# A change to a kernel

A Trainium2 kernel in Tile for eight cores. Each change is traced through the code before it is run; then its result is given, and at the end why.

## The inputs

From the reference program:

~~~python
kernel_name = 'mk_macaron_d1_jaxref_r4_e671de'
_drawn_inputs = setup_float32
def setup_float32(seed: int=0):
    np.random.seed(seed)
    _w = jnp.asarray
    def _L0_attn_setup():
        import jax, jax.numpy as jnp
        import numpy as np
        EMB, HEADS = (256, 16)
        S = EMB // HEADS
        key = jax.random.key(0)
        ks = jax.random.split(key, 7)
        b, t = (2, 512)
        sc = 0.02
        return {'x': jax.random.normal(ks[0], (b, t, EMB), jnp.float32), 'W_down': jax.random.normal(ks[1], (EMB, EMB), jnp.float32) * sc, 'tokeys': jax.random.normal(ks[2], (HEADS, S, S), jnp.float32) * sc, 'toqueries': jax.random.normal(ks[3], (HEADS, S, S), jnp.float32) * sc, 'tovalues': jax.random.normal(ks[4], (HEADS, S, S), jnp.float32) * sc, 'W_unify': jax.random.normal(ks[5], (EMB, EMB), jnp.float32) * sc, 'b_unify': jax.random.normal(ks[6], (EMB,), jnp.float32) * sc}
    _L0_attn_in = _L0_attn_setup()
    def _L0_ffn_setup():
        import jax, jax.numpy as jnp
        import numpy as np
        E = 8
        C = 320
        D = 256
        H = 1024
        B, S = (4, 512)
        key = jax.random.key(0)
        ks = jax.random.split(key, 12)
        sc = 0.02
        return {'input': jax.random.normal(ks[0], (B, S, D), jnp.float32), 'router_w': jax.random.normal(ks[1], (D, E), jnp.float32) * sc, 'router_b': jnp.zeros((E,), jnp.float32), 'w1': jax.random.normal(ks[2], (E, D, H), jnp.float32) * sc, 'b1': jnp.zeros((E, H), jnp.float32), 'w2': jax.random.normal(ks[3], (E, H, D), jnp.float32) * sc, 'b2': jnp.zeros((E, D), jnp.float32), 'ow1': jax.random.normal(ks[4], (D, H), jnp.float32) * sc, 'ob1': jnp.zeros((H,), jnp.float32), 'ow2': jax.random.normal(ks[5], (H, D), jnp.float32) * sc, 'ob2': jnp.zeros((D,), jnp.float32)}
    _L0_ffn_in = _L0_ffn_setup()
    _d = {'L0_attn_x': _L0_attn_in['x'], 'L0_attn_W_down': _L0_attn_in['W_down'], 'L0_attn_tokeys': _L0_attn_in['tokeys'], 'L0_attn_toqueries': _L0_attn_in['toqueries'], 'L0_attn_tovalues': _L0_attn_in['tovalues'], 'L0_attn_W_unify': _L0_attn_in['W_unify'], 'L0_attn_b_unify': _L0_attn_in['b_unify'], 'L0_ffn_router_w': _L0_ffn_in['router_w'], 'L0_ffn_router_b': _L0_ffn_in['router_b'], 'L0_ffn_w1': _L0_ffn_in['w1'], 'L0_ffn_b1': _L0_ffn_in['b1'], 'L0_ffn_w2': _L0_ffn_in['w2'], 'L0_ffn_b2': _L0_ffn_in['b2'], 'L0_ffn_ow1': _L0_ffn_in['ow1'], 'L0_ffn_ob1': _L0_ffn_in['ob1'], 'L0_ffn_ow2': _L0_ffn_in['ow2'], 'L0_ffn_ob2': _L0_ffn_in['ob2']}
    _x0 = _d['L0_attn_x']
    _d['L0_attn_x'] = jax.random.normal(jax.random.fold_in(jax.random.key(0), 1), (8, 1024, 256), dtype=_x0.dtype)
    del _x0
    return _d
def setup_float32(seed=0):
    import zlib
    import numpy as np
    out = dict(_drawn_inputs(seed))
    spreads = {'L0_ffn_router_b': (0.0, 0.1),
     'L0_ffn_b1': (0.0, 0.285),
     'L0_ffn_b2': (0.0, 0.1),
     'L0_ffn_ob1': (0.0, 0.1),
     'L0_ffn_ob2': (0.0, 0.1)}
    factors = {'L0_attn_W_down': 8.0,
     'L0_attn_tokeys': 8.0,
     'L0_attn_toqueries': 8.0,
     'L0_attn_tovalues': 8.0,
     'L0_attn_W_unify': 8.0,
     'L0_attn_b_unify': 7.205}
    for name, (base, spread) in spreads.items():
        noise = np.random.default_rng([zlib.crc32(name.encode()), seed]).standard_normal(out[name].shape)
        drawn = base * np.exp(spread * noise) if base else spread * noise
        out[name] = jnp.asarray(drawn.astype(out[name].dtype))
    for name, factor in factors.items():
        out[name] = (out[name] * factor).astype(out[name].dtype)
    return out
def setup_inputs():
    return {k: jnp.asarray(v).astype(jnp.bfloat16) for k, v in setup_float32(0).items()}
~~~

## The kernel

This version passes the check below. Parts that the changes do not touch are left out, as marked.

~~~python
import contextlib
from concourse import mybir
import concourse.bass as bass
from concourse.masks import make_identity, make_upper_triangular
from concourse.kernels.custom_comms.mesh import (
    tile_mesh_allgather_device,
    tile_mesh_alltoall_device,
    tile_mesh_reducescatter_device,
)
F32 = mybir.dt.float32
BF = mybir.dt.bfloat16
U32 = mybir.dt.uint32
I32 = mybir.dt.int32
AF = mybir.ActivationFunctionType
ALU = mybir.AluOpType
AX = mybir.AxisListType
ET = mybir.EngineType
GROUPS = [list(range(8))]
CAP = 320
YS = 384
PIECES = ((0, 3), (192, 2))
BIG = 100000.0
CORES = ("core_a", "core_b", "hbm")
ORDER = [7, 0, 1, 2, 3, 4, 5, 6]
EARLY1, LATE1 = [0, 1, 2, 3, 4, 5, 6], [7]
ROUNDS2, LATE2 = [[0, 1, 2, 3, 4]], [5, 6, 7]
FORCE_LATE = -1
FORCE_BAD = -1
def input_shard_spec():
    return {
        "L0_attn_x": (None, CORES, None),
        "L0_attn_W_down": (None, CORES),
        "L0_attn_tokeys": (CORES, None, None),
        "L0_attn_toqueries": (CORES, None, None),
        "L0_attn_tovalues": (CORES, None, None),
    }
def kernel(tc, ins, outs):
# ... lines 38 to 40 left out
    V, G, A, T, SY = nc.vector, nc.gpsimd, nc.scalar, nc.tensor, nc.sync
    es = contextlib.ExitStack()
    with es:
        sb = es.enter_context(tc.sbuf_pool(name="sb", bufs=1))
        wk = es.enter_context(tc.sbuf_pool(name="wk", bufs=2))
        pp = es.enter_context(tc.sbuf_pool(name="pp", bufs=3))
        dr = es.enter_context(tc.tile_pool(name="dr", bufs=1, space=bass.MemoryType.DRAM))
        psS = es.enter_context(tc.psum_pool(name="psS", bufs=2))
        psO = es.enter_context(tc.psum_pool(name="psO", bufs=1))
        psB = es.enter_context(tc.psum_pool(name="psB", bufs=3))
        es.enter_context(tc.manual_schedule())
        xt = sb.tile([128, 8, 256], BF, name="xt")
        for b0 in (6, 0, 2, 4):
            SY.dma_start(out=xt[:, b0 : b0 + 2, :], in_=x[b0 : b0 + 2, :, :].rearrange("b p f -> p b f"))
        rw = sb.tile([128, 2, 8], BF, name="rw")
        A.dma_start(out=rw[:], in_=ins["L0_ffn_router_w"][:, :].rearrange("(k p) e -> p k e", p=128))
        rb = sb.tile([128, 8], BF, name="rb")
        A.dma_start(out=rb[:], in_=ins["L0_ffn_router_b"][:].partition_broadcast(128))
        bT = sb.tile([72, 128], BF, name="bT")
        A.dma_start(out=bT[0:8, :], in_=ins["L0_ffn_ob1"][:].rearrange("(m p) -> m p", p=128))
        A.dma_start(out=bT[8:72, :], in_=ins["L0_ffn_b1"][:, :].rearrange("e (m p) -> (e m) p", p=128))
        ow1 = sb.tile([128, 2, 1024], BF, name="ow1")
        SY.dma_start(out=ow1[:], in_=ins["L0_ffn_ow1"][:, :].rearrange("(k p) h -> p k h", p=128))
        wd = sb.tile([128, 2, 32], BF, name="wd")
        A.dma_start(out=wd[:], in_=ins["L0_attn_W_down"][:, :].rearrange("(k p) c -> p k c", p=128))
        tqk = sb.tile([16, 3, 2, 16], BF, name="tqk")
        for t, nm in enumerate(("L0_attn_toqueries", "L0_attn_tokeys", "L0_attn_tovalues")):
            A.dma_start(out=tqk[:, t, :, :], in_=ins[nm][:, :, :].rearrange("h i k -> i h k"))
        ob2 = sb.tile([128, 256], BF, name="ob2")
        ow2 = sb.tile([128, 8, 256], BF, name="ow2")
        SY.dma_start(out=ow2[:], in_=ins["L0_ffn_ow2"][:, :].rearrange("(m p) f -> p m f", p=128))
        SY.dma_start(out=ob2[:], in_=ins["L0_ffn_ob2"][:].partition_broadcast(128))
        zero = sb.tile([128, 1280], BF, name="zero")
        G.memset(zero[:], 0.0)
        def make_contrib(tag, q=None):
            c = dr.tile([8 * CAP, 256], BF, name="contrib" + tag)
            cv = c[:].rearrange("(g a p) f -> g p a f", p=128, a=5)
            for g in range(4):
                (q or SY).dma_start(out=cv[g], in_=zero[:].rearrange("p (a f) -> p a f", f=256))
            return c
        contrib1 = make_contrib("1")
        bu = sb.tile([128, 256], BF, name="bu")
        SY.dma_start(out=bu[:], in_=ins["L0_attn_b_unify"][:].partition_broadcast(128))
        pid_s = SY.partition_id()
        w1 = sb.tile([128, 2, 1024], BF, name="w1")
        SY.dma_start(out=w1[:], in_=ins["L0_ffn_w1"][bass.ds(pid_s, 1), :, :].rearrange("o (k p) h -> p (o k) h", p=128))
        w2 = sb.tile([128, 8, 256], BF, name="w2")
        SY.dma_start(out=w2[:], in_=ins["L0_ffn_w2"][bass.ds(pid_s, 1), :, :].rearrange("o (m p) f -> p (o m) f", p=128))
        b2 = sb.tile([128, 256], BF, name="b2")
        SY.dma_start(out=b2[:], in_=ins["L0_ffn_b2"][bass.ds(pid_s, 1), :].rearrange("o f -> (o f)").partition_broadcast(128))
        wu = sb.tile([128, 2, 256], BF, name="wu")
        for r in range(8):
            SY.dma_start(out=wu[16 * r : 16 * r + 16, :, :], in_=ins["L0_attn_W_unify"][32 * r : 32 * r + 32, :].rearrange("(h i) f -> i h f", h=2))
        mhalf = sb.tile([128, 8], F32, name="mhalf")
        V.memset(mhalf[:], -0.5)
        warm = sb.tile([128, 8], F32, name="warm")
        A.activation(warm[:], mhalf[:], AF.Exp)
        idf = sb.tile([128, 128], F32, name="idf")
        make_identity(nc, idf[:])
        idb = sb.tile([128, 128], BF, name="idb")
        V.tensor_copy(idb[:], idf[:])
        trf = sb.tile([128, 128], F32, name="trf")
        make_upper_triangular(nc, trf[:], val=1.0, diag=True)
        trb = sb.tile([128, 128], BF, name="trb")
        V.tensor_copy(trb[:], trf[:])
        onesb = sb.tile([128, 1], BF, name="onesb")
        V.memset(onesb[:], 1.0)
        onesf = sb.tile([128, 128], F32, name="onesf")
        V.memset(onesf[:], 1.0)
        m1 = sb.tile([64, 8, 8], F32, name="m1")
        G.memset(m1[:], 1.0)
        G.affine_select(out=m1[:], in_=m1[:], pattern=[[-8, 8], [0, 8]], base=0, channel_multiplier=1, compare_op=ALU.is_ge, fill=0.0)
        G.affine_select(out=m1[:], in_=m1[:], pattern=[[8, 8], [1, 8]], base=0, channel_multiplier=-1, compare_op=ALU.is_gt, fill=0.0)
        pid = V.partition_id()
        v16 = sb.tile([64, 16], F32, name="v16")
        V.memset(v16[:, 0:8], 1.0)
        V.memset(v16[:, 8:16], 0.0)
        lt = sb.tile([64, 8], F32, name="lt")
        V.tensor_copy(lt[:], v16[:, bass.ds(8 - pid, 8)])
        wtie = sb.tile([128, 8, 8], F32, name="wtie")
        eoffc = sb.tile([128, 8, 8], F32, name="eoffc")
        eoffy = sb.tile([128, 8, 8], F32, name="eoffy")
# ... lines 123 to 126 left out
        bigt = sb.tile([128, 8, 8], F32, name="bigt")
        G.memset(bigt[:], BIG)
        lm = {}
        for tag, first in (("1", LATE1[0]), ("2", LATE2[0])):
            lm[tag] = sb.tile([64, 8], F32, name="lm" + tag)
            V.tensor_reduce(out=lm[tag][:, 0:1], in_=idf[0:64, 0:64].rearrange("p (e b) -> p e b", e=8)[:, :, first:8], axis=AX.XY, op=ALU.add)
        oh1 = sb.tile([128, 8, 8], BF, name="oh1")
        oh2 = sb.tile([128, 8, 8], BF, name="oh2")
        G.memset(oh2[:], 0.0)
        gmx = sb.tile([128, 8, 2, 1], F32, name="gmx")
        gmn = sb.tile([128, 8, 2, 1], F32, name="gmn")
        G.memset(gmx[:], 1.0)
        G.memset(gmn[:], 1.0)
        vas = []
        for i in range(2):
            va = sb.tile([128, 8, 2, 32], BF, name="va%d" % i)
            G.memset(va[:], 1.0)
            vas.append(va)
        bias = sb.tile([128, 72], F32, name="bias")
        bown = sb.tile([128, 8], F32, name="bown")
        ob2h = sb.tile([128, 256], F32, name="ob2h")
        b2h = sb.tile([128, 256], F32, name="b2h")
        xn = sb.tile([128, 8, 256], BF, name="xn")
        xnT = sb.tile([128, 2, 8, 128], BF, name="xnT")
        z1 = sb.tile([128, 8, 256], BF, name="z1")
        x1 = sb.tile([128, 8, 256], F32, name="x1")
        x1u = sb.tile([128, 8, 256], F32, name="x1u")
        x2 = sb.tile([128, 8, 256], F32, name="x2")
        xn2 = sb.tile([128, 8, 256], BF, name="xn2")
        xn2T = sb.tile([128, 2, 8, 128], BF, name="xn2T")
        z2 = sb.tile([128, 8, 256], BF, name="z2")
        wq = sb.tile([128, 2, 2, 64], BF, name="wq")
        wkk = sb.tile([128, 2, 2, 64], BF, name="wkk")
        wv = sb.tile([128, 2, 2, 16], BF, name="wv")
        tasks = []
        now = [0]
        phase = ["head"]
        done = set()
        def spawn(prio, gen, delay=0):
            tasks.append([prio, gen, now[0] + delay])
        def start(prio, gen):
            _, delay = next(gen)
            spawn(prio, gen, delay)
        def run(s, credit):
            now[0] = s
            tasks.sort(key=lambda t: t[0])
            n = 0
            while n < len(tasks):
                t = tasks[n]
                while credit > 0 and t[2] <= s:
                    try:
                        cost, delay = next(t[1])
# ... lines 179 to 183 left out
                n += 1
            tasks[:] = [t for t in tasks if t[1] is not None]
            return credit
        def until(cond):
            while not cond():
                yield 0, 1
        held_banks = [0]
        def grab(most=2):
            yield from until(lambda: held_banks[0] < most)
            held_banks[0] += 1
        def drop():
            held_banks[0] -= 1
        def drain(gen):
            for _ in gen:
                pass
        def ln_stats(tiles, src):
            n = len(tiles)
            st = wk.tile([128, n, 6], F32, name="st%d" % n, bufs=4)
            mv = wk.tile([128, n, 2], F32, name="mv%d" % n, bufs=4)
            for j, b in enumerate(tiles):
                V.bn_stats(st[:, j, :], src(b))
                V.bn_aggr(mv[:, j, :], st[:, j, :])
            rs = wk.tile([128, n], F32, name="rs%d" % n, bufs=4)
            G.tensor_scalar(rs[:], mv[:, :, 1], 1e-5, None, op0=ALU.add)
            G.tensor_tensor(out=rs[:], in0=rs[:], in1=mhalf[:, 0:n], op=ALU.pow)
            return lambda j, b, dst: V.tensor_scalar(dst, src(b), mv[:, j, 0:1], rs[:, j : j + 1], op0=ALU.subtract, op1=ALU.mult)
        def front():
            pairs = ([6, 7], [0, 1], [2, 3], [4, 5])
            mvs, rss, nms, pts = [], [], [], []
            def stats(n):
                st = wk.tile([128, 2, 6], F32, name="st2", bufs=4)
                mv = wk.tile([128, 2, 2], F32, name="mv2", bufs=4)
                for j, b in enumerate(pairs[n]):
                    V.bn_stats(st[:, j, :], xt[:, b, :])
                for j, b in enumerate(pairs[n]):
                    V.bn_aggr(mv[:, j, :], st[:, j, :])
                rs = wk.tile([128, 2], F32, name="rs2", bufs=4)
                G.tensor_scalar(rs[:], mv[:, :, 1], 1e-5, None, op0=ALU.add)
                G.tensor_tensor(out=rs[:], in0=rs[:], in1=mhalf[:, 0:2], op=ALU.pow)
                mvs.append(mv)
                rss.append(rs)
            def norms(n):
                mv, rs, (b0, b1) = mvs[n], rss[n], pairs[n]
                nm = wk.tile([128, 1], F32, name="nm2", bufs=4)
                V.scalar_tensor_tensor(out=nm[:], in0=mv[:, 0, 0:1], scalar=-1.0, in1=rs[:, 0:1], op0=ALU.mult, op1=ALU.mult)
                A.activation(xn[:, b0, :], xt[:, b0, :], AF.Identity, bias=nm[:], scale=rs[:, 0:1])
                V.tensor_scalar(xn[:, b1, :], xt[:, b1, :], mv[:, 1, 0:1], rs[:, 1:2], op0=ALU.subtract, op1=ALU.mult)
            def flip(n):
                b0 = pairs[n][0]
                p = psB.tile([128, 2, 2, 128], BF, name="ptx", tag="m")
                for j, b in enumerate(pairs[n]):
                    for k in range(2):
                        T.transpose(p[:, k, j, :], xn[:, b, k * 128 : (k + 1) * 128], idb[:])
                V.tensor_copy(xnT[:, :, b0 : b0 + 2, :], p[:])
                done.update(("xn", b) for b in pairs[n])
# ... lines 239 to 251 left out
        def route(tiles, xnT, oh):
            n = len(tiles)
            pl = psB.tile([128, 8, 8], F32, name="pl", tag="m")
# ... lines 255 to 257 left out
            lg = wk.tile([128, n, 8], F32, name="lg%d" % n)
            V.tensor_tensor(out=lg[:], in0=pl[:, 0:n, :], in1=rb[:].unsqueeze(1).to_broadcast([128, n, 8]), op=ALU.add)
            mx = wk.tile([128, n], F32, name="mx%d" % n)
# ... lines 261 to 267 left out
        def positions(tag, oh, late, lmask, res, with_bad=False, idx=True, after_idc=None):
            mine = wk.tile([64, 2], F32, name="mine")
            pc = psB.tile([64, 2], F32, name="pc", tag="m")
            T.matmul(pc[:, 0:1], oh[:].rearrange("p e b -> p (e b)"), onesb[:], start=True, stop=True)
            if with_bad:
                bd = wk.tile([128, 8, 2, 1], F32, name="bd")
                V.tensor_scalar(bd[:], gmn[:], 1e-25, None, op0=ALU.is_lt)
                V.scalar_tensor_tensor(out=bd[:], in0=gmx[:], scalar=1e30, in1=bd[:], op0=ALU.is_gt, op1=ALU.add)
                bs = wk.tile([128, 1], F32, name="bs")
# ... lines 277 to 282 left out
            every = wk.tile([64, 8, 2], F32, name="every")
# ... lines 284 to 291 left out
            j1 = wk.tile([64, 8], F32, name="j1")
            V.tensor_tensor(out=j1[:], in0=ev, in1=lt[:], op=ALU.mult)
            part = wk.tile([64, 1], F32, name="part")
            V.tensor_reduce(out=part[:], in_=j1[:], axis=AX.X, op=ALU.add)
            tot = wk.tile([64, 1], F32, name="tot")
            V.tensor_reduce(out=tot[:], in_=ev, axis=AX.X, op=ALU.add)
            rhs = wk.tile([64, 64], F32, name="rhs")
            V.tensor_scalar(rhs[:], idf[0:64, 0:64], part[:], None, op0=ALU.mult)
            V.scalar_tensor_tensor(out=rhs[:], in0=m1[:].rearrange("p e b -> p (e b)"), scalar=tot[:], in1=rhs[:], op0=ALU.mult, op1=ALU.add)
            yield from until(lambda: held_banks[0] < 2)
            pr = psB.tile([128, 8, 8], F32, name="pr", tag="m")
            prf = pr[:].rearrange("p e b -> p (e b)")
            T.matmul(prf, trb[:], oh[:].rearrange("p e b -> p (e b)"), start=True, stop=False)
            if late:
                pg = psB.tile([64, 16], F32, name="pg", tag="m")
                pf = pg
                T.matmul(pf[:, 0:1], m1[:].rearrange("p e b -> p (e b)"), tot[:], start=True, stop=True)
            T.matmul(prf, onesf[0:64, :], rhs[:], start=False, stop=True)
            if late:
                nl = len(late)
                fr = wk.tile([64, 2], F32, name="fr")
                V.tensor_reduce(out=fr[:, 1:2], in_=every[:, :, 1], axis=AX.X, op=ALU.add)
                V.scalar_tensor_tensor(out=fr[:, 0:1], in0=tot[:], scalar=0.5, in1=lmask, op0=ALU.is_gt, op1=ALU.mult)
                V.scalar_tensor_tensor(out=fr[:, 0:1], in0=pf[:, 0:1], scalar=float(CAP) - 0.5, in1=fr[:, 0:1], op0=ALU.is_lt, op1=ALU.mult)
                T.matmul(pg[0:1, 8:10], onesf[0:64, 0:1], fr[:], start=True, stop=True)
                mk = sb.tile([128, 8, nl], F32, name="mk" + tag)
                V.scalar_tensor_tensor(out=mk[:], in0=pr[:, :, late[0] : late[0] + nl], scalar=float(CAP) + 0.5,
                                       in1=oh[:, :, late[0] : late[0] + nl], op0=ALU.is_le, op1=ALU.mult)
            if idx:
                u = wk.tile([128, 8, 8], F32, name="u")
                V.scalar_tensor_tensor(out=u[:], in0=pr[:], scalar=float(CAP) + 0.5, in1=bigt[:], op0=ALU.is_gt, op1=ALU.mult)
                V.tensor_tensor(out=u[:], in0=u[:], in1=pr[:], op=ALU.add)
                w = wk.tile([128, 8, 8], F32, name="w")
                V.tensor_scalar(w[:], pr[:], 192.5, 64.0, op0=ALU.is_gt, op1=ALU.mult)
                d = wk.tile([128, 8, 8], F32, name="d")
                def index(nm, eo):
                    ix = sb.tile([128, 8], U32, name=nm + tag)
                    V.tensor_tensor(out=d[:], in0=u[:], in1=eo[:], op=ALU.add)
                    V.tensor_tensor(out=d[:], in0=d[:], in1=oh[:], op=ALU.mult)
                    df = wk.tile([128, 8], F32, name="df")
                    V.tensor_reduce(out=df[:], in_=d[:].rearrange("p e b -> p b e"), axis=AX.X, op=ALU.add)
                    V.tensor_copy(ix[:], df[:])
                    res[nm] = ix
                index("idc", eoffc)
                if after_idc:
                    after_idc()
            if late:
                fl = sb.tile([1, 16], I32, name="fl" + tag)
# ... lines 340 to 342 left out
            if idx:
                V.tensor_tensor(out=u[:], in0=u[:], in1=w[:], op=ALU.add)
                index("idy", eoffy)
            done.add(("pos", tag))
            yield 320, 0
        def act_free():
            return phase[0] != "attention"
        def relu(dst, src, bcol, act):
            if act:
                A.activation(dst, src, AF.Relu, bias=bcol)
            else:
                V.tensor_scalar(dst, src, bcol, 0.0, op0=ALU.add, op1=ALU.max)
        def overflow(tiles, xnT, z, mark=None):
            n, b0 = len(tiles), tiles[0]
            hT = wk.tile([128, 8, n * 128], BF, name="hTo%d" % n, bufs=3 if n == 1 else 1)
            per = 4 if n == 1 else 1
            for m0 in range(0, 8, per):
                yield from grab()
                ph = psB.tile([128, per, n * 128], F32, name="pho", tag="m")
                for mi in range(per):
                    m = m0 + mi
                    for k in range(2):
                        T.matmul(ph[:, mi, :], ow1[:, k, m * 128 : (m + 1) * 128], xnT[:, k, b0 : b0 + n, :].rearrange("p b t -> p (b t)"), start=(k == 0), stop=(k == 1))
                    if per > 1 and mi == 1:
                        yield 512, 0
                for mi in range(per):
                    m = m0 + mi
                    relu(hT[:, m, :], ph[:, mi, :], bias[:, m : m + 1], act_free() and (m % 2 == 0 or phase[0] == "head"))
                drop()
                yield (512 if n == 1 else 256 * n), 0
            if n == 1:
                yield 0, 1
            for j, b in enumerate(tiles):
                yield from grab()
                py = psB.tile([128, 256], F32, name="pyo", tag="m")
                for m in range(8):
                    T.matmul(py[:], hT[:, m, j * 128 : (j + 1) * 128], ow2[:, m, :], start=(m == 0), stop=(m == 7))
                    if m % 2 and m < 7:
                        yield 512, 0
                V.scalar_tensor_tensor(out=z[:, b, :], in0=py[:], scalar=0.5, in1=ob2h[:], op0=ALU.mult, op1=ALU.add)
                drop()
                if mark:
                    done.add((mark, b))
                yield 512, 0
        def dispatch(tag, tiles, contrib, res, xn, z, zmark, after):
            prev = []
            for n, b in enumerate(tiles):
                si = G.indirect_dma_start(
                    out=contrib[:], out_offset=bass.IndirectOffsetOnAxis(ap=res["idc"][:, b : b + 1], axis=0),
                    in_=xn[:, b, :], in_offset=None, bounds_check=8 * CAP - 1, oob_is_err=False)
                for q in prev:
                    tc.declare_no_dep(si.ins, q, reason="the ranks of distinct tokens are distinct rows")
                prev.append(si.ins)
                if n == 3:
                    yield 0, 1
                    yield from until(lambda: "ln0" in done)
            yield from until(lambda: "ag0" in done)
            if tag == "1":
                V.tensor_scalar(b2h[:], b2[:], 0.5, None, op0=ALU.mult)
            cv = contrib[:].rearrange("(s q) f -> s q f", s=8)
            yall = dr.tile([8 * YS, 256], BF, name="yall" + tag)
            yv = yall[:].rearrange("(r q) f -> r q f", r=8)
            def scatter_sum(n):
                q0, na = PIECES[n]
                buf = wk.tile([64, na, 256], BF, name="buf%d" % n, bufs=1)
                tile_mesh_reducescatter_device(
                    tc, buf[:], cv[:, q0 : q0 + 64 * na, :], "R S (p a) f -> S p a f", sizes={"a": na, "p": 64}, replica_groups=GROUPS, op=ALU.add)
                return buf
            bufs = [scatter_sum(0)]
            yield 0, 5
            bufs.append(scatter_sum(1))
            y = wk.tile([128, 3, 256], BF, name="y", bufs=1)
            for n, (q0, na) in enumerate(PIECES):
                nq = 64 * na
                buf = bufs[n]
                pt = psB.tile([128, 2, na, 64], BF, name="pt%d" % n, tag="m")
                bufT = wk.tile([128, 2, nq], BF, name="bufT%d" % n, bufs=1)
# ... lines 420 to 425 left out
                hT = wk.tile([128, 8, nq], BF, name="hTe%d" % n, bufs=1)
                per = 512 // nq
                for m0 in range(0, 8, per):
                    ph = psB.tile([128, per, nq], F32, name="phe", tag="m")
                    for mi in range(per):
                        m = m0 + mi
                        for k in range(2):
                            T.matmul(ph[:, mi, :], w1[:, k, m * 128 : (m + 1) * 128], bufT[:, k, :], start=(k == 0), stop=(k == 1))
                    for mi in range(per):
                        m = m0 + mi
                        relu(hT[:, m, :], ph[:, mi, :], bown[:, m : m + 1], act_free() and m % 2 == 0)
                    yield 2 * per * nq, 0
                yield 0, (1 if not act_free() else 0)
                for t in range(-(-nq // 128)):
                    sz = min(128, nq - 128 * t)
                    tt = 2 * n + t
                    yield from grab()
                    py = psB.tile([128, 256], F32, name="pye", tag="m")
                    for m in range(8):
                        T.matmul(py[0:sz, :], hT[:, m, t * 128 : t * 128 + sz], w2[:, m, :], start=(m == 0), stop=(m == 7))
                        if m == 3:
                            yield 1024, 0
                    V.scalar_tensor_tensor(out=y[0:sz, tt, :], in0=py[0:sz, :], scalar=0.5, in1=b2h[0:sz, :], op0=ALU.mult, op1=ALU.add)
                    drop()
                    yield 1024, 0
                if n == 0:
                    V.tensor_copy(y[64:128, 1, :], y[64:128, 0, :])
                    tile_mesh_allgather_device(tc, yv[:, 0:256, :], y[:, 0:2, :], "R q t f -> S R (t q) f", replica_groups=GROUPS, stream="d")
                else:
                    tile_mesh_allgather_device(tc, yv[:, 256:384, :], y[:, 2, :], "R q f -> S R q f", replica_groups=GROUPS, stream="d")
            yield 0, 4
            for b in tiles:
                yield from until(lambda: (zmark, b) in done)
                G.indirect_dma_start(
                    out=z[:, b, :], out_offset=None, in_=yall[:],
                    in_offset=bass.IndirectOffsetOnAxis(ap=res["idy"][:, b : b + 1], axis=0),
                    bounds_check=8 * YS - 1, oob_is_err=False)
                after(b)
                yield 0, (4 if tag == "1" else 0)
        def late_dense(late, xnT, z, mk, fl, engines):
            lc = wk.tile([128, 8], F32, name="lc", bufs=1)
            V.tensor_reduce(out=lc[:], in_=mk[:], axis=AX.X, op=ALU.add)
            pl = psB.tile([1, 8], F32, name="pgl", tag="m")
            T.matmul(pl[:], onesf[:, 0:1], lc[:], start=True, stop=True)
            V.tensor_copy(fl[:, 8:16], pl[:])
            for e in range(8):
                ve = nc.values_load(fl[0:1, 8 + e : 9 + e], engines=engines, min_val=0, max_val=128 * len(late))
                with tc.If(ve > 0):
                    lw1 = wk.tile([128, 2, 1024], BF, name="lw1", bufs=1)
                    SY.dma_start(out=lw1[:], in_=ins["L0_ffn_w1"][e, :, :].rearrange("(k p) h -> p k h", p=128))
                    lw2 = wk.tile([128, 8, 256], BF, name="lw2", bufs=1)
                    SY.dma_start(out=lw2[:], in_=ins["L0_ffn_w2"][e, :, :].rearrange("(m p) f -> p m f", p=128))
                    lb2 = wk.tile([128, 256], BF, name="lb2", bufs=1)
                    SY.dma_start(out=lb2[:], in_=ins["L0_ffn_b2"][e, :].partition_broadcast(128))
                    lbh = wk.tile([128, 256], F32, name="lbh", bufs=1)
                    V.tensor_scalar(lbh[:], lb2[:], 0.5, None, op0=ALU.mult)
                    n, b0 = len(late), late[0]
                    hT = wk.tile([128, 8, n * 128], BF, name="hTl%d" % n, bufs=1)
                    for m in range(8):
                        ph = psB.tile([128, n * 128], F32, name="phl", tag="m")
                        for k in range(2):
                            T.matmul(ph[:], lw1[:, k, m * 128 : (m + 1) * 128], xnT[:, k, b0 : b0 + n, :].rearrange("p b t -> p (b t)"), start=(k == 0), stop=(k == 1))
                        relu(hT[:, m, :], ph[:], bias[:, 8 + 8 * e + m : 9 + 8 * e + m], False)
                    for j, b in enumerate(late):
                        py = psB.tile([128, 256], F32, name="pyl", tag="m")
                        for m in range(8):
                            T.matmul(py[:], hT[:, m, j * 128 : (j + 1) * 128], lw2[:, m, :], start=(m == 0), stop=(m == 7))
                        dl = wk.tile([128, 256], F32, name="dl", bufs=1)
                        V.scalar_tensor_tensor(out=dl[:], in0=py[:], scalar=0.5, in1=lbh[:], op0=ALU.mult, op1=ALU.add)
                        V.tensor_tensor(out=dl[:], in0=dl[:], in1=z[:, b, :], op=ALU.subtract)
                        V.scalar_tensor_tensor(out=z[:, b, :], in0=dl[:], scalar=mk[:, e, j : j + 1], in1=z[:, b, :], op0=ALU.mult, op1=ALU.add)
        def biases():
            pb = psB.tile([128, 72], BF, name="pb", tag="m")
            T.transpose(pb[:], bT[:], idb[0:72, 0:72])
            V.tensor_copy(bias[:], pb[:])
            V.tensor_copy(bown[:], bias[:, bass.ds(pid * 8 + 8, 8)])
        def attn_weights():
            tT = wk.tile([16, 3, 2, 16], BF, name="tT", bufs=1)
            pT = psB.tile([16, 3, 2, 16], BF, name="pT", tag="m")
# ... lines 505 to 508 left out
            wdT = wk.tile([16, 2, 2, 128], BF, name="wdT", bufs=1)
            pw = psB.tile([16, 2, 2, 128], BF, name="pw", tag="m")
            for k in range(2):
                for h in range(2):
                    T.transpose(pw[:, k, h, :], wd[:, k, h * 16 : (h + 1) * 16], idb[:])
            V.tensor_copy(wdT[:], pw[:])
            V.memset(wq[:], 0.0)
            V.memset(wkk[:], 0.0)
            yield 512, 1
            pz = psB.tile([128, 2, 3, 2, 16], F32, name="pz", tag="m")
            for k in range(2):
                for t in range(3):
                    for h in range(2):
                        T.matmul(pz[:, k, t, h, :], wdT[:, k, h, :], tT[:, t, h, :], start=True, stop=True)
            V.tensor_copy(wq[:, :, :, 0:16], pz[:, :, 0, :, :])
            V.tensor_copy(wkk[:, :, :, 0:16], pz[:, :, 1, :, :])
            V.tensor_copy(wv[:], pz[:, :, 2, :, :])
            yield 512, 0
        qkvs = {}
        def qkv(i, first=True):
            b = ORDER[i]
            if first:
                yield from until(lambda: ("z1", b) in done)
                V.tensor_tensor(out=x1[:, b, :], in0=z1[:, b, :], in1=xt[:, b, :], op=ALU.add)
            xa = wk.tile([128, 256], BF, name="xa")
            norm = ln_stats([b], lambda b: x1[:, b, :])
            done.add("ln%d" % i)
            yield 0, (1 if phase[0] == "head" else 2)
            norm(0, b, xa[:])
            if phase[0] != "head":
                yield 0, 1
            p = psB.tile([128, 2, 128], BF, name="pa", tag="m")
            for k in range(2):
                T.transpose(p[:, k, :], xa[:, k * 128 : (k + 1) * 128], idb[:])
            xm = wk.tile([128, 256], BF, name="xm")
            V.tensor_copy(xm[:], p[:].rearrange("p k t -> p (k t)"))
            xall = wk.tile([128, 8, 256], BF, name="xall")
            tile_mesh_allgather_device(tc, xall[:], xm[:], "R p f -> S p R f", replica_groups=GROUPS, stream="x")
            G.tensor_tensor(out=x1u[:, b, :], in0=x1[:, b, :], in1=bu[:], op=ALU.add)
            done.add("ag%d" % i)
            yield 256, (2 if phase[0] == "head" else 6)
            qT = wk.tile([128, 1024], BF, name="qT")
            kT = wk.tile([128, 1024], BF, name="kT")
            va = vas[i % 2]
            xq = xall[:].rearrange("p r (k j q t) -> p k q r j t", k=2, j=2, q=2)
            for dst, w in ((kT, wkk), (qT, wq)):
                for h in range(2):
                    yield from grab()
                    pq = psB.tile([128, 512], F32, name="pq", tag="m")
                    for k in range(2):
                        mv = xall[:, 4 * h : 4 * h + 4, k * 128 : (k + 1) * 128] if w is wkk else xq[:, k, h, :, :, :]
                        T.matmul(pq[:], w[:, k, :, :].rearrange("p h i -> p (h i)"), mv, start=(k == 0), stop=(k == 1))
                        if k == 0:
                            yield 512, 0
                    V.tensor_copy(dst[:, h * 512 : (h + 1) * 512], pq[:])
                    drop()
                    yield 512, 0
            pv = psB.tile([128, 256], F32, name="pv", tag="m")
            for c in range(4):
                for k in range(2):
                    T.matmul(pv[32 * c : 32 * c + 32, :], wv[:, k, :, :].rearrange("p h i -> p (h i)"),
                             xall[:, :, k * 128 + 32 * c : k * 128 + 32 * c + 32], start=(k == 0), stop=(k == 1), skip_group_check=True)
            vt = wk.tile([128, 256], F32, name="vt")
            V.transpose(vt[:], pv[:])
            V.tensor_copy(va[:, :, :, 0:16], vt[:].rearrange("p (r h i) -> p r h i", r=8, h=2))
            qkvs[i] = (qT, kT, va)
            yield 640, 0
        def unify(b, oT):
            pu = psB.tile([128, 256], F32, name="pu", tag="m")
            for h in range(2):
                for j in range(2):
                    T.matmul(pu[64 * j : 64 * j + 64, :], oT[:, j, h, :, :].rearrange("p q t -> p (q t)"), wu[:, h, :],
                             start=(h == 0), stop=(h == 1), skip_group_check=True)
            V.tensor_tensor(out=x2[:, b, :], in0=pu[:], in1=x1u[:, b, :], op=ALU.add)
            norm = ln_stats([b], lambda b: x2[:, b, :])
            yield 512, 2
            norm(0, b, xn2[:, b, :])
            yield 0, 1
            p3 = psB.tile([128, 2, 128], BF, name="p3", tag="m")
            for k in range(2):
                T.transpose(p3[:, k, :], xn2[:, b, k * 128 : (k + 1) * 128], idb[:])
            V.tensor_copy(xn2T[:, :, b, :], p3[:])
            yield 256, 1
            route([b], xn2T, oh2)
            done.add(("oh2", b))
            yield 64, 0
        def finish(i, acc):
            b = ORDER[i]
            aT = wk.tile([128, 8, 2, 32], F32, name="aT")
            V.transpose(aT[:].rearrange("p r j i -> p (r j i)"), acc[:])
            rc = wk.tile([128, 8, 2, 1], F32, name="rc")
            V.reciprocal(rc[:], aT[:, :, :, 16:17])
            o = wk.tile([128, 8, 32], BF, name="o")
            V.tensor_tensor(out=o[:].rearrange("p r (j i) -> p r j i", j=2), in0=aT[:, :, :, 0:16],
                            in1=rc[:].to_broadcast([128, 8, 2, 16]), op=ALU.mult)
            og = wk.tile([128, 8, 32], BF, name="og")
            tile_mesh_alltoall_device(tc, og[:], o[:], replica_groups=GROUPS, stream="a")
            V.tensor_tensor(out=gmx[:], in0=gmx[:], in1=aT[:, :, :, 16:17], op=ALU.max)
            V.tensor_tensor(out=gmn[:], in0=gmn[:], in1=aT[:, :, :, 16:17], op=ALU.min)
            yield 0, (4 if act_free() else 5)
            ogp = wk.tile([128, 2, 8, 16], BF, name="ogp")
            V.tensor_copy(ogp[:].rearrange("p j r i -> p r j i"), og[:].rearrange("p r (j i) -> p r j i", j=2))
            yield 0, 1
            p2 = psB.tile([128, 2, 128], BF, name="p2", tag="m")
            for j in range(2):
                T.transpose(p2[:, j, :], ogp[:, j, :, :].rearrange("p r i -> p (r i)"), idb[:])
            oT = wk.tile([128, 2, 2, 2, 32], BF, name="oT")
            V.tensor_copy(oT[:].rearrange("p j h q t -> p j q h t"), p2[:].rearrange("p j (q h t) -> p j q h t", q=2, h=2))
            yield 256, 1
            yield from unify(b, oT)
            spawn(3, tile2(b), 0)
        def tile2(b):
            yield from overflow([b], xn2T, z2, "z2o")
            if b in LATE2:
                yield from emit([b])
        def emit(tiles):
            n = len(tiles)
            oo = wk.tile([128, n, 256], BF, name="oo%d" % n)
            for j, b in enumerate(tiles):
                V.tensor_tensor(out=oo[:, j, :], in0=z2[:, b, :], in1=x2[:, b, :], op=ALU.add)
            oall = wk.tile([128, 8, n, 256], BF, name="oall%d" % n)
            tile_mesh_allgather_device(tc, oall[:].rearrange("p r j f -> p r (j f)"), oo[:].rearrange("p j f -> p (j f)"), "R p f -> S p R f", replica_groups=GROUPS, stream="o")
            yield 0, 5
            for j, b in enumerate(tiles):
                SY.dma_start(out=out[b, :, :].rearrange("(r p) f -> p r f", p=128), in_=oall[:, :, j, :])
            yield 0, 0
        def ffn1():
            yield from until(lambda: all(("xn", b) in done for b in range(8)))
            route(list(range(8)), xnT, oh1)
            yield 64, 0
            res = {}
            V.tensor_scalar(ob2h[:], ob2[:], 0.5, None, op0=ALU.mult)
            yield from positions("1", oh1, LATE1, lm["1"][:, 0:1], res, after_idc=lambda: start(0.5, dispatch("1", EARLY1, contrib1, res, xn, z1, "z1o", lambda b: spawn(0, mark("z1", b), 2))))
            yield from until(lambda: all(("z1o", b) in done for b in LATE1))
            some(ov1, 1)
            eng = (ET.PE, ET.DVE, ET.SP)
            v = nc.values_load(res["fl"][0:1, 0:1], engines=eng, min_val=0, max_val=64)
            with tc.If(v > FORCE_LATE if FORCE_LATE >= 0 else v > 0):
                late_dense(LATE1, xnT, z1, res["mk"], res["fl"], eng)
            done.update(("z1", b) for b in LATE1)
        def held(gen):
            yield from until(lambda: "ag0" in done)
            yield from gen
        def mark(what, b):
            done.add((what, b))
            yield 0, 0
        def over1():
            yield from overflow([0, 1, 2, 3], xnT, z1, "z1o")
            yield from until(lambda: "ag1" in done)
            for b in (4, 5, 6):
                yield from overflow([b], xnT, z1, "z1o")
        ov1 = over1()
        def some(gen, n):
            for _ in range(n):
                next(gen)
        def ffn2():
            for n, rnd in enumerate(ROUNDS2):
                contrib = make_contrib("2%d" % n, A)
                yield from until(lambda: all(("oh2", b) in done for b in rnd))
                res = {}
                yield from positions("2%d" % n, oh2, None, None, res)
                got = []
                def after(b, rnd=rnd, got=got):
                    got.append(b)
                    if len(got) == 2 or b == rnd[-1]:
                        spawn(2, emit(got[:]), 2)
                        got.clear()
                start(0.5, dispatch("2%d" % n, rnd, contrib, res, xn2, z2, "z2o", after))
        def qk(c):
            i, r, qc = c // 16, c % 16 // 2, c % 2
            qT, kT, _ = qkvs[i]
            S = psS.tile([128, 2, 512], F32, name="S")
            for h in range(2):
                T.matmul(S[:, h, :], kT[64 * h : 64 * h + 64, r * 128 : (r + 1) * 128], qT[64 * h : 64 * h + 64, qc * 512 : (qc + 1) * 512], start=True, stop=True)
            return S
        accs = {}
        def pv(g, P):
            i, r = g // 8, g % 8
            if r == 0:
                accs[i] = psO.tile([128, 512], F32, name="acc")
            for qc in range(2):
                for h in range(2):
                    p = 32 * (h + 2 * qc)
                    T.matmul(accs[i][p : p + 32, :], qkvs[i][2][:, r, h, :], P[:, qc, h, :], start=(r == 0), stop=(r == 7), skip_group_check=True)
            if r == 7:
                gen = finish(i, accs.pop(i))
                _, delay = next(gen)
                spawn(0, gen, delay)
# ... lines 697 to 709 left out
        S = {0: qk(0)}
# ... lines 711 to 714 left out
        for c in range(128):
# ... lines 716 to 743 left out
            if c % 2 == 0:
                P = pp.tile([128, 2, 2, 512], BF, name="P")
# ... lines 746 to 771 left out
~~~

## The check

Each version is built for the chip and then run in the instruction-level simulator with its race detector on. The run must end, and the outputs must be finite and agree with the reference within bounds. A version can fail by a data race, a semaphore race, a deadlock, NaN or inf, wrong values, a read of memory that it has not written, or a refusal by the build. The simulator fills memory that was never written with NaN and refuses most reads of bytes that still belong to an earlier tile. Tile gives a tile its slot at its first write; tiles of one tag take their slots in the order in which the code first writes them, while other ready work may be reordered; a deadlock over slots is found when the kernel is built.

## Change 1, to the kernel above

~~~diff
--- before.py
+++ after.py
@@ -23,6 +23,7 @@
 CORES = ("core_a", "core_b", "hbm")
 ORDER = [7, 0, 1, 2, 3, 4, 5, 6]
 EARLY1, LATE1 = [0, 1, 2, 3, 4, 5, 6], [7]
+GROUPS2 = [[7], [0, 1], [2, 3], [4, 5], [6]]
 ROUNDS2, LATE2 = [[0, 1, 2, 3, 4]], [5, 6, 7]
 FORCE_LATE = -1
 FORCE_BAD = -1
@@ -142,6 +143,12 @@
             va = sb.tile([128, 8, 2, 32], BF, name="va%d" % i)
             G.memset(va[:], 1.0)
             vas.append(va)
+        qTs, kTs = [], []
+        for i in range(2):
+            for nm, lst in (("qT", qTs), ("kT", kTs)):
+                t = sb.tile([128, 1024], BF, name="%s%d" % (nm, i))
+                G.memset(t[:], 0.0)
+                lst.append(t)
         bias = sb.tile([128, 72], F32, name="bias")
         bown = sb.tile([128, 8], F32, name="bown")
         ob2h = sb.tile([128, 256], F32, name="ob2h")
@@ -149,14 +156,13 @@
         xn = sb.tile([128, 8, 256], BF, name="xn")
         xnT = sb.tile([128, 2, 8, 128], BF, name="xnT")
         z1 = sb.tile([128, 8, 256], BF, name="z1")
-        x1 = sb.tile([128, 8, 256], F32, name="x1")
         x1u = sb.tile([128, 8, 256], F32, name="x1u")
         x2 = sb.tile([128, 8, 256], F32, name="x2")
         xn2 = sb.tile([128, 8, 256], BF, name="xn2")
         xn2T = sb.tile([128, 2, 8, 128], BF, name="xn2T")
         z2 = sb.tile([128, 8, 256], BF, name="z2")
-        wq = sb.tile([128, 2, 2, 64], BF, name="wq")
-        wkk = sb.tile([128, 2, 2, 64], BF, name="wkk")
+        wq = sb.tile([128, 2, 2, 16], BF, name="wq")
+        wkk = sb.tile([128, 2, 2, 16], BF, name="wkk")
         wv = sb.tile([128, 2, 2, 16], BF, name="wv")
         tasks = []
         now = [0]
@@ -354,8 +360,8 @@
                 V.tensor_scalar(dst, src, bcol, 0.0, op0=ALU.add, op1=ALU.max)
         def overflow(tiles, xnT, z, mark=None):
             n, b0 = len(tiles), tiles[0]
-            hT = wk.tile([128, 8, n * 128], BF, name="hTo%d" % n, bufs=3 if n == 1 else 1)
-            per = 4 if n == 1 else 1
+            hT = wk.tile([128, 8, n * 128], BF, name="hTo%d" % n, tag="hTo%d" % n if n < 3 else "hTbig", bufs={1: 3, 2: 2}.get(n, 1))
+            per = {1: 4, 2: 2}.get(n, 1)
             for m0 in range(0, 8, per):
                 yield from grab()
                 ph = psB.tile([128, per, n * 128], F32, name="pho", tag="m")
@@ -363,13 +369,13 @@
                     m = m0 + mi
                     for k in range(2):
                         T.matmul(ph[:, mi, :], ow1[:, k, m * 128 : (m + 1) * 128], xnT[:, k, b0 : b0 + n, :].rearrange("p b t -> p (b t)"), start=(k == 0), stop=(k == 1))
-                    if per > 1 and mi == 1:
+                    if per == 4 and mi == 1 or per == 2 and mi == 0:
                         yield 512, 0
                 for mi in range(per):
                     m = m0 + mi
                     relu(hT[:, m, :], ph[:, mi, :], bias[:, m : m + 1], act_free() and (m % 2 == 0 or phase[0] == "head"))
                 drop()
-                yield (512 if n == 1 else 256 * n), 0
+                yield (512 if n <= 2 else 256 * n), 0
             if n == 1:
                 yield 0, 1
             for j, b in enumerate(tiles):
@@ -480,7 +486,7 @@
                     lbh = wk.tile([128, 256], F32, name="lbh", bufs=1)
                     V.tensor_scalar(lbh[:], lb2[:], 0.5, None, op0=ALU.mult)
                     n, b0 = len(late), late[0]
-                    hT = wk.tile([128, 8, n * 128], BF, name="hTl%d" % n, bufs=1)
+                    hT = wk.tile([128, 8, n * 128], BF, name="hTl%d" % n, tag="hTbig", bufs=1)
                     for m in range(8):
                         ph = psB.tile([128, n * 128], F32, name="phl", tag="m")
                         for k in range(2):
@@ -512,16 +518,14 @@
                 for h in range(2):
                     T.transpose(pw[:, k, h, :], wd[:, k, h * 16 : (h + 1) * 16], idb[:])
             V.tensor_copy(wdT[:], pw[:])
-            V.memset(wq[:], 0.0)
-            V.memset(wkk[:], 0.0)
             yield 512, 1
             pz = psB.tile([128, 2, 3, 2, 16], F32, name="pz", tag="m")
             for k in range(2):
                 for t in range(3):
                     for h in range(2):
                         T.matmul(pz[:, k, t, h, :], wdT[:, k, h, :], tT[:, t, h, :], start=True, stop=True)
-            V.tensor_copy(wq[:, :, :, 0:16], pz[:, :, 0, :, :])
-            V.tensor_copy(wkk[:, :, :, 0:16], pz[:, :, 1, :, :])
+            V.tensor_copy(wq[:], pz[:, :, 0, :, :])
+            V.tensor_copy(wkk[:], pz[:, :, 1, :, :])
             V.tensor_copy(wv[:], pz[:, :, 2, :, :])
             yield 512, 0
         qkvs = {}
@@ -529,9 +533,10 @@
             b = ORDER[i]
             if first:
                 yield from until(lambda: ("z1", b) in done)
-                V.tensor_tensor(out=x1[:, b, :], in0=z1[:, b, :], in1=xt[:, b, :], op=ALU.add)
+                x1 = wk.tile([128, 256], F32, name="x1")
+                V.tensor_tensor(out=x1[:], in0=z1[:, b, :], in1=xt[:, b, :], op=ALU.add)
             xa = wk.tile([128, 256], BF, name="xa")
-            norm = ln_stats([b], lambda b: x1[:, b, :])
+            norm = ln_stats([b], lambda b: x1[:])
             done.add("ln%d" % i)
             yield 0, (1 if phase[0] == "head" else 2)
             norm(0, b, xa[:])
@@ -544,25 +549,31 @@
             V.tensor_copy(xm[:], p[:].rearrange("p k t -> p (k t)"))
             xall = wk.tile([128, 8, 256], BF, name="xall")
             tile_mesh_allgather_device(tc, xall[:], xm[:], "R p f -> S p R f", replica_groups=GROUPS, stream="x")
-            G.tensor_tensor(out=x1u[:, b, :], in0=x1[:, b, :], in1=bu[:], op=ALU.add)
+            G.tensor_tensor(out=x1u[:, b, :], in0=x1[:], in1=bu[:], op=ALU.add)
             done.add("ag%d" % i)
             yield 256, (2 if phase[0] == "head" else 6)
-            qT = wk.tile([128, 1024], BF, name="qT")
-            kT = wk.tile([128, 1024], BF, name="kT")
+            qT, kT = qTs[i % 2], kTs[i % 2]
             va = vas[i % 2]
-            xq = xall[:].rearrange("p r (k j q t) -> p k q r j t", k=2, j=2, q=2)
-            for dst, w in ((kT, wkk), (qT, wq)):
+            yield from grab()
+            pk = psB.tile([128, 2, 256], F32, name="pk", tag="m")
+            for t, w in ((0, wkk), (1, wq)):
+                for c in range(4):
+                    for k in range(2):
+                        T.matmul(pk[32 * c : 32 * c + 32, t, :], w[:, k, :, :].rearrange("p h i -> p (h i)"),
+                                 xall[:, 2 * c : 2 * c + 2, k * 128 : (k + 1) * 128], start=(k == 0), stop=(k == 1), skip_group_check=True)
+                if t == 0:
+                    yield 512, 0
+            kq = wk.tile([128, 2, 256], BF, name="kq")
+            V.tensor_copy(kq[:, 0, :], pk[:, 0, :])
+            V.tensor_copy(kq[:, 1, :].rearrange("p (q j t) -> p j q t", q=2, j=4), pk[:, 1, :].rearrange("p (j q t) -> p j q t", q=2, j=4))
+            drop()
+            for c in range(4):
                 for h in range(2):
-                    yield from grab()
-                    pq = psB.tile([128, 512], F32, name="pq", tag="m")
-                    for k in range(2):
-                        mv = xall[:, 4 * h : 4 * h + 4, k * 128 : (k + 1) * 128] if w is wkk else xq[:, k, h, :, :, :]
-                        T.matmul(pq[:], w[:, k, :, :].rearrange("p h i -> p (h i)"), mv, start=(k == 0), stop=(k == 1))
-                        if k == 0:
-                            yield 512, 0
-                    V.tensor_copy(dst[:, h * 512 : (h + 1) * 512], pq[:])
-                    drop()
-                    yield 512, 0
+                    src = slice(32 * c + 16 * h, 32 * c + 16 * h + 16)
+                    SY.dma_start(out=kT[64 * h : 64 * h + 16, c * 256 : (c + 1) * 256], in_=kq[src, 0, :])
+                    SY.dma_start(out=qT[64 * h : 64 * h + 16, :].rearrange("p (q c n) -> p q c n", q=2, c=4)[:, :, c, :],
+                                 in_=kq[src, 1, :].rearrange("p (q n) -> p q n", q=2))
+            yield 512, 0
             pv = psB.tile([128, 256], F32, name="pv", tag="m")
             for c in range(4):
                 for k in range(2):
@@ -616,11 +627,14 @@
             V.tensor_copy(oT[:].rearrange("p j h q t -> p j q h t"), p2[:].rearrange("p j (q h t) -> p j q h t", q=2, h=2))
             yield 256, 1
             yield from unify(b, oT)
-            spawn(3, tile2(b), 0)
-        def tile2(b):
-            yield from overflow([b], xn2T, z2, "z2o")
-            if b in LATE2:
-                yield from emit([b])
+            for grp in GROUPS2:
+                if b in grp and all(("oh2", t) in done for t in grp):
+                    spawn(3, tile2(grp), 0)
+        def tile2(tiles):
+            yield from overflow(tiles, xn2T, z2, "z2o")
+            late = [b for b in tiles if b in LATE2]
+            if late:
+                yield from emit(late)
         def emit(tiles):
             n = len(tiles)
             oo = wk.tile([128, n, 256], BF, name="oo%d" % n)
~~~

### Trace

**Step 1. Hunks in order.**
- A new constant `GROUPS2` pairs round-2 tiles: [7], [0,1], [2,3], [4,5], [6].
- `qTs`, `kTs`: four persistent [128,1024] BF tiles, zeroed by `G.memset`.
- The `sb` tile `x1` is dropped, and `wq`/`wkk` shrink from 64 to 16 columns per head.
- `overflow`: `hT` gets tag `hTo1` (3 slots), `hTo2` (2) or `hTbig` (1), and `per` becomes 2 for n = 2.
- `late_dense`: `hTl1` moves to tag `hTbig`, 1 slot.
- `attn_weights`: the memsets go, and whole-tile copies replace the sliced ones.
- `qkv`: `x1` becomes a `wk` tile. Keys and queries go through one PSUM tile `pk`, an SBUF tile `kq` and 16 DMAs on the SY queue.
- `finish`/`tile2`: overflow runs per group.

**Step 2. Do the K addresses agree?** For each c, 32 stationary columns (h i) meet `xall[:, 2 * c : 2 * c + 2, ...]`, 256 moving columns. The result lands in `pk[32c:32c+32, 0, :]`. The DMA takes rows 32c+16h..+16 to `kT[64h:64h+16, c*256:(c+1)*256]`. For c = 0 these are ranks 0 and 1 at columns 0..255; for c = 3 they are ranks 6 and 7 at 768..1023. The old column was r*128+t, so the two layouts agree.

**Step 3. Do the Q addresses agree?** The old `xq` gave column q*512 + r*64 + j*32 + t. In `pk[:, 1, :]` a column is (j4, q, t), with j4 = 2*rr + j and t of 32. The copy writes q*128 + j4*32 + t. The DMA adds c: q*512 + c*128 + rr*64 + j*32 + t. With r = 2c+rr, that is the old column for c = 0, 2 and 3 alike.

**Step 4. Does `start` in `pk` lose a sum?** The tile is 2*256*4 = 2048 bytes, one bank. The Trainium skill's PSUM page says that a first matmul clears the written-bits of the bank in its quadrants, and not the data. Each (t, c) group finishes its k = 1 before the next group in that quadrant starts. Nothing accumulates afterwards, so the t = 0 values survive. Output partitions 0, 32, 64 and 96 are legal column tiles.

**Step 5. Are rows 16..63 defined?** `qk` reads `kT[64 * h : 64 * h + 64, ...]`. Rows 16..63 and 80..127 come from `G.memset(t[:], 0.0)`, and the DMAs never write them. Rows 0..15 and 64..79 come from the DMAs, all 1024 columns over four c. For `wq`/`wkk`, `V.tensor_copy(wq[:], pz[:, :, 0, :, :])` covers the whole tile, so the removed memsets leave no gap. Reuse of slot i%2 by i+2 is a WAR on a tracked tile, against matmuls already traced.

**Step 6. Does a reader of the old `x1` remain?** The printed readers are `ln_stats` and the `G.tensor_tensor` into `x1u`, both changed. A call with `first=False` would leave `x1` unset, but no printed line makes one; the callers are left out. This stays open and is given little weight.

**Step 7. Do the groups spawn once, and is every tile emitted?** `finish` for tile 0 finds ("oh2",1) missing, and tile 1's finds both, so it spawns [0,1]. A double spawn needs tile 0's last step to come after tile 1's `done.add`. Tile 0's accumulator closes 16 chunks earlier, so this is remote. Group [4,5] marks both tiles, emits 5, and leaves 4 to `after`. Tiles 6 and 7 are emitted alone. `dispatch` waits on ("z2o", 4), which arrives after tile 5.

**Step 8. Does overflow with n = 2 fit?** `ph` is [128,2,256] F32, one bank, and group mi = 0 closes before mi = 1 starts. The yield at mi = 0 happens under `grab`, as the yield of the n = 1 case does. `hTo2` is 4096 bytes per slot.

**Step 9. Can the two users of `hTbig` be live together?** One is `hTo4`, from `overflow([0, 1, 2, 3], ...)` in `over1`, 8192 bytes. Another is `hTl1` in `late_dense`. There is one slot. In `ffn1` the order is:
- `some(ov1, 1)`
- `with tc.If(...)`: `late_dense(LATE1, ...)`
- `done.update(("z1", b) for b in LATE1)`

`some` advances `ov1` by one yield. If `ov1` is fresh and a bank is free, that runs m0 = 0: two matmuls, `relu(hT[:, 0, :], ...)`, `drop()`, then `yield (512 if n <= 2 else 256 * n), 0`. That relu is the first write of `hTo4`, so it takes the only slot. Seven more m0 writes remain, and so do all the reads by the `ow2` matmuls.

**Step 10. Could `ov1` be past its four-tile part by then?** That part takes 8 yields for m0, plus 4 tiles of 3 mid yields and 1 closing yield: 24 in all without waits. Hidden lines may also step `ov1`, so the exact count is not visible. The printed helper `held(gen)` holds a generator until "ag0". "ag0" comes from `qkv(0)`, whose tile is 7 and which waits for ("z1", 7). That mark is added only after the `If` block. If the rest of `ov1` runs through `held`, as the helper suggests, it is traced after `late_dense`. The single extra step just before the `If` also suggests filler from an unfinished generator; on a finished four-tile part it would only poll "ag1".

**Step 11. What happens then?** Inside the `If`, `relu(hT[:, m, :], ph[:], ...)` is the first write of `hTl1` and needs the slot of `hTo4`. That slot is released after `hTo4`'s last reader, a PE matmul placed after the `If` on the same in-order engines. The kernel uses `manual_schedule`, so that work is not moved ahead. The `If` is scheduled whether or not its condition holds at run time. The vector write waits for a release that stands behind it: a cycle, visible when slots are assigned. Before the change the tags `hTo4` and `hTl1` were separate, so no such wait existed.

**Step 12. Space.** Four 2048-byte tiles replace two double-buffered ones of the same total. `x1` falls from 8192 to 2048 bytes, `hTo2` adds 8192, `kq` adds 2048 and `hTl1` frees 2048. Growth is under 2 KiB, and the total cannot be formed.

**Step 13. Weighing.** The attention rewrite agrees in addresses, bits and zero rows. The fault that stands is the single `hTbig` slot, held by a half-done `hTo4` across the `If` that needs it. It would be met at the build on every schedule, and it depends only on hidden stepping not having finished the four-tile part. The hidden callers of `qkv` rank far below. The forecast is a slot deadlock.

Verdict before the run: it deadlocks (chance of passing: 21 in 100).

### Result

The version deadlocked.

~~~text
concourse.bass_interp.DeadlockException: Deadlock detected!
Tile hTl1_561 (needed by I-534, BassTileConditionalBlock from kernel.py::660) is waiting for a slot of tag 'hTbig' of pool 'wk' (bufs=1); all of that tag's slots are held by hTo4_454.
If the tiles on a line above must be live at the same time, raise bufs= for their tag or give some of them another tag.
Core 0, ins I-1077, InstTensorTensor from kernel.py::537 deadlocked waiting for instruction I-941, InstTensorScalarPtr from kernel.py::502 to complete in instruction I-1077
Core 0, ins I-1077, InstTensorTensor from kernel.py::537 deadlocked waiting for instruction I-606, InstTensorScalarPtr from kernel.py::502 to complete in instruction I-1077
Core 0, ins I-1077, InstTensorTensor from kernel.py::537 deadlocked waiting for instruction I-534, BassTileConditionalBlock from kernel.py::660 to start in instruction I-1077
Core 0, ins I-1081, InstBNStats from /o
~~~

## Trying a fix

Steps 9 to 11 found it: hTl1_561, needed by the conditional I-534 (line 660), waits for the one hTbig slot, held by hTo4_454. The message is cut after I-1081. The repair must give hTl1 storage that no unfinished hTo4 holds; a separate tag does so without moving either work.

~~~diff
--- before.py
+++ after.py
@@ -487,5 +487,5 @@
                     V.tensor_scalar(lbh[:], lb2[:], 0.5, None, op0=ALU.mult)
                     n, b0 = len(late), late[0]
-                    hT = wk.tile([128, 8, n * 128], BF, name="hTl%d" % n, tag="hTbig", bufs=1)
+                    hT = wk.tile([128, 8, n * 128], BF, name="hTl%d" % n, tag="hTl%d" % n, bufs=1)
                     for m in range(8):
                         ph = psB.tile([128, n * 128], F32, name="phl", tag="m")
~~~

For `hTl1` the conditional block then waits only for the slot of its own tag, as in the passing kernel, and `hTo4` keeps `hTbig` across it. The patch costs 8192 bytes per partition, 2048 for `hTl1` and 6144 for `hTl3`; the printed tiles sum to roughly 200 KB of about 213 KB, so space likely suffices. The hidden risk is in the attention DMAs and grouped overflow, which the build has not yet let run. Their addresses traced correctly, so passing is likely. Chance of passing: 82 in 100.

The patched version passed the check.

The pass confirms that the separate tag `hTl1` removes the slot cycle: the patch cures the fault and adds no order. It gives up the 8192 bytes that the shared slot saved for `hTl1` and `hTl3`, while the rest of the change stays. The run tested the space as a whole, not the forecast's rough sum. The printed lines show no second place to mend. The patched version was not run on a chip.

## Why change 1 failed

A tile gets its slot at its first write, and a one-slot tag serves one live tile. Here the first write of `hTl1`, inside the conditional block, needed the `hTbig` slot, which `hTo4` held and would give back only after its last reader. Before the change the default tags, taken from the names `hTo4` and `hTl1`, kept the two tiles apart. That the rest of `ov1` is traced behind the block is likely; its caller is left out.

On a chip. The build stops while the instructions are being ordered, so no program exists and nothing reaches a chip.

The trace in hindsight. Steps 9 to 11 decided it. Step 10 rested on left-out callers and a guess about `held`; the result settles that `hTo4` was still live at the block.

Step 12's bound, "Growth is under 2 KiB", holds for the failing version, but not by the items that the step lists. The `sb` tile `x1` was 8\*256\*4 = 8192 bytes and its `wk` successor takes 2\*1024 = 2048, a fall of 6144. `hTo2` adds 2\*4096 = 8192, `kq` 2\*1024 = 2048, and `hTl1` frees 2048; `wq` and `wkk` shrink by 2\*(512-128) = 768 bytes in all. The listed items alone come to exactly 2048 bytes; with the shrinkage of `wq` and `wkk` and the 6144 bytes that `hTl3` (`LATE2`, n = 3) frees, both of which the step omits, the net is a fall of 4864 bytes. The patched version takes the 8192 bytes of `hTl1` and `hTl3` back, so its net growth is 3328 bytes, and it passed.

The patched version keeps the attention rewrite and the grouped tiles, and its pass supports steps 2 to 8 in the simulator.

To carry over. When two tiles are merged under one single-slot tag, check whether any use of the first tile is traced behind the first write of the second and cannot be moved ahead of it. A generator that is stepped part-way before a conditional block is one way in which this arises.
